# A limit on outstanding indirect DMAs from the gpsimd queue: the token scatters into the expert order and the gathers of expert rows back

A Trainium2 kernel in raw Bass, reviewed for correctness before it was run.

## The reference

~~~python
import numpy as np
import jax
import jax.numpy as jnp
def _softmax(x, axis=-1):
    return jax.nn.softmax(x, axis=axis)
def _gelu(x):
    return jax.nn.gelu(x, approximate=True)
def _silu(x):
    return jax.nn.silu(x)
def _sigmoid(x):
    return jax.nn.sigmoid(x)
def _layernorm(x, axis=-1, eps=1e-05):
    m = jnp.mean(x, axis=axis, keepdims=True)
    v = jnp.var(x, axis=axis, keepdims=True)
    return (x - m) / jnp.sqrt(v + eps)
def _scatter_add(tgt, idx, src, axis=0):
    return tgt.at[idx].add(src)
def _segment_sum(src, seg, n):
    return jax.ops.segment_sum(src, seg, n)
kernel_name = 'mk_prb_d1_jaxref_r8_bf7ebf'
def setup_inputs(seed: int=0):
    np.random.seed(seed)
    _w = jnp.asarray
    def _L0_attn_setup():
        import jax, jax.numpy as jnp
        import numpy as np
        DIM = 256
        STATE = 64
        DT_RANK = 128
        CHUNK = 64
        key = jax.random.key(seed)
        ks = jax.random.split(key, 8)
        B, L, D, N, R = (4, 256, DIM, STATE, DT_RANK)
        x = jax.random.normal(ks[0], (B, L, D), dtype=jnp.float32)
        norm_w = jnp.ones((D,), jnp.float32)
        norm_b = jnp.zeros((D,), jnp.float32)
        x_proj_w = jax.random.normal(ks[1], (R + 2 * N, D), jnp.float32) * (1.0 / np.sqrt(D))
        dt_proj_w = jax.random.normal(ks[2], (D, R), jnp.float32) * (1.0 / np.sqrt(R))
        dt_proj_b = jax.random.normal(ks[3], (D,), jnp.float32) * 0.01
        A_log = jnp.log(jnp.tile(jnp.arange(1, N + 1, dtype=jnp.float32)[None, :], (D, 1)))
        D_param = jnp.ones((D,), jnp.float32)
        out_proj_w = jax.random.normal(ks[4], (D, D), jnp.float32) * (1.0 / np.sqrt(D))
        return {'x': x, 'norm_w': norm_w, 'norm_b': norm_b, 'x_proj_w': x_proj_w, 'dt_proj_w': dt_proj_w, 'dt_proj_b': dt_proj_b, 'A_log': A_log, 'D_param': D_param, 'out_proj_w': out_proj_w}
    _L0_attn_in = _L0_attn_setup()
    def _L0_ffn_setup():
        import jax, jax.numpy as jnp
        import numpy as np
        from jax import lax
        HIDDEN = 256
        N_EXPERTS = 64
        TOP_K = 6
        N_GROUP = 8
        TOPK_GROUP = 4
        MOE_INTER = 128
        SHARED_INTER = 512
        ROUTED_SCALE = 2.5
        def relu2(x):
            r = jax.nn.relu(x)
            return r * r
        def _route(x2d, gate_w, gate_bias):
            T = x2d.shape[0]
            logits = jnp.einsum('th,eh->te', x2d.astype(jnp.float32), gate_w.astype(jnp.float32))
            scores = jax.nn.sigmoid(logits)
            scores_b = scores + gate_bias[None, :]
            grp = scores_b.reshape(T, N_GROUP, N_EXPERTS // N_GROUP)
            grp_score = lax.top_k(grp, 2)[0].sum(axis=-1)
            _, gidx = lax.top_k(grp_score, TOPK_GROUP)
            gmask = jax.nn.one_hot(gidx, N_GROUP, dtype=jnp.float32).sum(axis=1)
            emask = jnp.repeat(gmask, N_EXPERTS // N_GROUP, axis=1)
            masked = jnp.where(emask > 0, scores_b, -jnp.inf)
            _, eidx = lax.top_k(masked, TOP_K)
            w = jnp.take_along_axis(scores, eidx, axis=1)
            w = w / (w.sum(axis=-1, keepdims=True) + 1e-20) * ROUTED_SCALE
            route_w = jnp.zeros((T, N_EXPERTS), jnp.float32).at[jnp.arange(T)[:, None], eidx].set(w)
            return route_w
        key = jax.random.key(seed)
        ks = jax.random.split(key, 7)
        s_h = 1.0 / np.sqrt(HIDDEN)
        s_i = 1.0 / np.sqrt(MOE_INTER)
        s_s = 1.0 / np.sqrt(SHARED_INTER)
        return {'hidden_states': jax.random.normal(ks[0], (2, 64, HIDDEN), jnp.float32), 'gate_w': jax.random.normal(ks[1], (N_EXPERTS, HIDDEN), jnp.float32) * s_h, 'gate_bias': jax.random.normal(ks[2], (N_EXPERTS,), jnp.float32) * 0.1, 'w_up_shared': jax.random.normal(ks[3], (HIDDEN, SHARED_INTER), jnp.float32) * s_h, 'w_down_shared': jax.random.normal(ks[4], (SHARED_INTER, HIDDEN), jnp.float32) * s_s, 'w1_experts': jax.random.normal(ks[5], (N_EXPERTS, HIDDEN, MOE_INTER), jnp.float32) * s_h, 'w2_experts': jax.random.normal(ks[6], (N_EXPERTS, MOE_INTER, HIDDEN), jnp.float32) * s_i}
    _L0_ffn_in = _L0_ffn_setup()
    _d = {'L0_attn_x': _L0_attn_in['x'], 'L0_attn_norm_w': _L0_attn_in['norm_w'], 'L0_attn_norm_b': _L0_attn_in['norm_b'], 'L0_attn_x_proj_w': _L0_attn_in['x_proj_w'], 'L0_attn_dt_proj_w': _L0_attn_in['dt_proj_w'], 'L0_attn_dt_proj_b': _L0_attn_in['dt_proj_b'], 'L0_attn_A_log': _L0_attn_in['A_log'], 'L0_attn_D_param': _L0_attn_in['D_param'], 'L0_attn_out_proj_w': _L0_attn_in['out_proj_w'], 'L0_ffn_gate_w': _L0_ffn_in['gate_w'], 'L0_ffn_gate_bias': _L0_ffn_in['gate_bias'], 'L0_ffn_w_up_shared': _L0_ffn_in['w_up_shared'], 'L0_ffn_w_down_shared': _L0_ffn_in['w_down_shared'], 'L0_ffn_w1_experts': _L0_ffn_in['w1_experts'], 'L0_ffn_w2_experts': _L0_ffn_in['w2_experts']}
    _x0 = _d['L0_attn_x']
    _d['L0_attn_x'] = jax.random.normal(jax.random.fold_in(jax.random.key(seed), 1), (2, 1024, 256), dtype=_x0.dtype)
    del _x0
    return _d
def reference(L0_attn_x, L0_attn_norm_w, L0_attn_norm_b, L0_attn_x_proj_w, L0_attn_dt_proj_w, L0_attn_dt_proj_b, L0_attn_A_log, L0_attn_D_param, L0_attn_out_proj_w, L0_ffn_gate_w, L0_ffn_gate_bias, L0_ffn_w_up_shared, L0_ffn_w_down_shared, L0_ffn_w1_experts, L0_ffn_w2_experts):
    def _L0_attn_ref(x, norm_w, norm_b, x_proj_w, dt_proj_w, dt_proj_b, A_log, D_param, out_proj_w):
        import jax, jax.numpy as jnp
        import numpy as np
        DIM = 256
        STATE = 64
        DT_RANK = 128
        CHUNK = 64
        B, L, D = x.shape
        N = STATE
        mu = jnp.mean(x, axis=-1, keepdims=True)
        var = jnp.var(x, axis=-1, keepdims=True)
        xn = (x - mu) / jnp.sqrt(var + 1e-05) * norm_w + norm_b
        proj = xn @ x_proj_w.T
        R = dt_proj_w.shape[1]
        delta, B_ssm, C_ssm = jnp.split(proj, [R, R + N], axis=-1)
        delta = jax.nn.softplus(delta @ dt_proj_w.T + dt_proj_b)
        A = -jnp.exp(A_log)
        c_idx = jnp.arange(L) % CHUNK
        C_used = C_ssm[:, c_idx, :]
        def step(h, inp):
            dt, b, xt, c = inp
            dA = jnp.exp(dt[:, :, None] * A)
            h = dA * h + dt[:, :, None] * b[:, None, :] * xt[:, :, None]
            y = jnp.einsum('bdn,bn->bd', h, c)
            return (h, y)
        h0 = jnp.zeros((B, D, N), x.dtype)
        xs = (jnp.moveaxis(delta, 1, 0), jnp.moveaxis(B_ssm, 1, 0), jnp.moveaxis(xn, 1, 0), jnp.moveaxis(C_used, 1, 0))
        _, ys = jax.lax.scan(step, h0, xs)
        y = jnp.moveaxis(ys, 0, 1)
        return (y + x * D_param) @ out_proj_w.T
    def _L0_ffn_ref(hidden_states, gate_w, gate_bias, w_up_shared, w_down_shared, w1_experts, w2_experts):
        import jax, jax.numpy as jnp
        import numpy as np
        from jax import lax
        HIDDEN = 256
        N_EXPERTS = 64
        TOP_K = 6
        N_GROUP = 8
        TOPK_GROUP = 4
        MOE_INTER = 128
        SHARED_INTER = 512
        ROUTED_SCALE = 2.5
        def relu2(x):
            r = jax.nn.relu(x)
            return r * r
        def _route(x2d, gate_w, gate_bias):
            T = x2d.shape[0]
            logits = jnp.einsum('th,eh->te', x2d.astype(jnp.float32), gate_w.astype(jnp.float32))
            scores = jax.nn.sigmoid(logits)
            scores_b = scores + gate_bias[None, :]
            grp = scores_b.reshape(T, N_GROUP, N_EXPERTS // N_GROUP)
            grp_score = lax.top_k(grp, 2)[0].sum(axis=-1)
            _, gidx = lax.top_k(grp_score, TOPK_GROUP)
            gmask = jax.nn.one_hot(gidx, N_GROUP, dtype=jnp.float32).sum(axis=1)
            emask = jnp.repeat(gmask, N_EXPERTS // N_GROUP, axis=1)
            masked = jnp.where(emask > 0, scores_b, -jnp.inf)
            _, eidx = lax.top_k(masked, TOP_K)
            w = jnp.take_along_axis(scores, eidx, axis=1)
            w = w / (w.sum(axis=-1, keepdims=True) + 1e-20) * ROUTED_SCALE
            route_w = jnp.zeros((T, N_EXPERTS), jnp.float32).at[jnp.arange(T)[:, None], eidx].set(w)
            return route_w
        orig_shape = hidden_states.shape
        x2d = hidden_states.reshape(-1, HIDDEN)
        shared = jnp.einsum('ti,ih->th', relu2(jnp.einsum('th,hi->ti', x2d, w_up_shared)), w_down_shared)
        route_w = _route(x2d, gate_w, gate_bias)
        h = jnp.einsum('th,ehi->tei', x2d, w1_experts)
        a = relu2(h) * route_w[:, :, None].astype(x2d.dtype)
        routed = jnp.einsum('tei,eih->th', a, w2_experts)
        return (shared + routed).reshape(orig_shape)
    x = L0_attn_x
    xn = _layernorm(x, axis=-1)
    x = x + _L0_attn_ref(xn, L0_attn_norm_w, L0_attn_norm_b, L0_attn_x_proj_w, L0_attn_dt_proj_w, L0_attn_dt_proj_b, L0_attn_A_log, L0_attn_D_param, L0_attn_out_proj_w) + _L0_ffn_ref(xn, L0_ffn_gate_w, L0_ffn_gate_bias, L0_ffn_w_up_shared, L0_ffn_w_down_shared, L0_ffn_w1_experts, L0_ffn_w2_experts)
    return x
_drawn_inputs = setup_inputs
def setup_inputs(seed=0):
    import zlib
    import numpy as np
    out = dict(_drawn_inputs(seed))
    spreads = {'L0_attn_norm_w': (1.0, 0.2), 'L0_attn_norm_b': (0.0, 0.1), 'L0_attn_D_param': (1.0, 0.6)}
    factors = {'L0_attn_dt_proj_b': 8.0}
    for name, (base, spread) in spreads.items():
        noise = np.random.default_rng([zlib.crc32(name.encode()), seed]).standard_normal(out[name].shape)
        drawn = base * np.exp(spread * noise) if base else spread * noise
        out[name] = jnp.asarray(drawn.astype(out[name].dtype))
    for name, factor in factors.items():
        out[name] = (out[name] * factor).astype(out[name].dtype)
    return out
~~~

## The kernel before

This version passed the check below.

Parts that the change does not touch are left out, as marked.

~~~python
import numpy as np
import concourse.bass as bass
from concourse import mybir
from contextlib import ExitStack
P = 128
T = 2048
NBATCH = 2
L = T // NBATCH
D = 256
N = 64
RANK = 128
PERIOD = 64
EXPERTS, TOPK, GROUPS, TOPG = 64, 6, 8, 4
INTER, SHARED = 128, 512
SCALE = 2.5
EPS = 1e-5
BIG = 1e30
TT = T // P
BLK = 8
CH = D // BLK
PAIRS = CH // 2
SL = NBATCH * PAIRS
GRP = 8
PRE = 1
NPRE = PRE * SL
LATE = (BLK - 1) * SL + 7
COMB = 2
ON_PE = 4
EARLY = 16
MBUF = 3
NPAIR = 80
SLOTS = SL // 2 * (BLK - 1 - PRE)
REST = 14
FIRST = 2
DEFER = 0
NMT = 2 * NPAIR
NXT = NMT
DLEAD, GLEAD, ULEAD = 2, 4, 3
SUB = 4
NPK = 4
NGS = 4
GSLEAD = 8
YPART = {1: (0, 6), 3: (6, 11), 5: (11, 16)}
assert LATE == (BLK - 1) * SL + GSLEAD - 1 and NMT >= (T * TOPK + EXPERTS * (P - 1)) // P
PARTS = 3
ROWS = PARTS * 2 * SUB
RING = 18
def state_space_and_experts(nc, x, xprojT, dtT, vecs, A_l, outT, gateT, gbias, w_up, w_down, w_exp, out):
    f32, bf16 = mybir.dt.float32, mybir.dt.bfloat16
    i32, u32 = mybir.dt.int32, mybir.dt.uint32
    ALU, ACT, AX = mybir.AluOpType, mybir.ActivationFunctionType, mybir.AxisListType
    ctx = ExitStack()
    with ctx:
        def sb(name, shape, dt=f32):
            return ctx.enter_context(nc.sbuf_tensor(name, shape, dt))
        def sem(name):
            return ctx.enter_context(nc.semaphore(name))
        pk_d = nc.dram_tensor("pk_d", (NBATCH * D // (2 * SUB), P, 512), bf16, kind="Internal").ap()
        xg_d = nc.dram_tensor("xg_d", (NXT * P, D), f32, kind="Internal").ap()
        xs_d = nc.dram_tensor("xs_d", (T, D), f32, kind="Internal").ap()
        yg_d = nc.dram_tensor("yg_d", (NMT * P, D), f32, kind="Internal").ap()
        g_d = nc.dram_tensor("g_d", (D, NBATCH, L), f32, kind="Internal").ap()
        ys_d = nc.dram_tensor("ys_d", (D, NBATCH, L), f32, kind="Internal").ap()
        map_d = nc.dram_tensor("map_d", (2 * P, 1), u32, kind="Internal").ap()
        X = sb("X", [P, TT, D])
        XN = sb("XN", [P, TT, D])
        xnT = sb("xnT", [P, 2, T])
        vec = sb("vec", [P, 2, 4])
        wn = sb("wn", [P, TT, TOPK])
        slot = sb("slot", [P, TOPK, TT], i32)
        emap = sb("emap", [1, 2 * P], u32)
        ident = sb("ident", [P, P])
        Aneg = sb("Aneg", [P, P + PAIRS])
        Acur = sb("Acur", [P, NBATCH, PAIRS])
        B2 = sb("B2", [P, T])
        CB = sb("CB", [P, NBATCH, PERIOD, 32])
        H = sb("H", [P, 2 * GRP, L])
        U = sb("U", [P, 4, L])
        GS = sb("GS", [P, 2, L])
        PK = sb("PK", [P, NPK, 512], bf16)
        sel = sb("sel", [P, SUB, P], bf16)
        YS = sb("YS", [P, 2, P])
        XG = sb("XG", [P, MBUF, 2, D])
        WE = sb("WE", [P, MBUF, 2, 2 * INTER + D])
        W1 = WE[:, :, :, 0:2 * INTER].rearrange("p a u (k i) -> p a u k i", k=2)
        W2 = WE[:, :, :, 2 * INTER:]
        XT = sb("XT", [P, 2, 2, P])
        RL = sb("RL", [P, 2, P])
        AS = sb("AS", [P, 2, P])
        YO = sb("YO", [P, MBUF, 2, D])
        ps = ctx.enter_context(nc.psum_tensor("ps", [P, 8, 512], f32))
# ... lines 92 to 119 left out
        OH = [H[:, 8 + k // 2, k % 2 * 512:(k % 2 + 1) * 512].bitcast(bf16) for k in range(TOPK)]
# ... lines 121 to 136 left out
        nwt = sb("nwt", [P, 2, TT])
        rtmp = sb("rtmp", [P, 2, TT])
        s_x = [sem(f"x_loaded{c}") for c in range(4)]
        w_in = sem("w_in")
        bias_in = sem("bias_in")
        alog_in = sem("alog_in")
        wend_in = sem("wend_in")
        wsh_in = sem("wsh_in")
        x_again = sem("x_again")
        sh_mm = sem("sh_mm")
        sh_copied = sem("sh_copied")
        xs_stored = sem("xs_stored")
        zeros_stored = sem("zeros_stored")
        zero_set = sem("zero_set")
        consts = sem("consts")
        gate_exp = sem("gate_exp")
        stats_ready = sem("stats_ready")
        sqrt_ready = sem("sqrt_ready")
        xn_ready = sem("xn_ready")
        job_done = sem("job_done")
        xnT_evac = sem("xnT_evac")
        xn2T_evac = sem("xn2T_evac")
        logits_mm = sem("logits_mm")
        act_evac = sem("act_evac")
        dve_evac = sem("dve_evac")
        proj_mm = sem("proj_mm")
        a_exp = sem("a_exp")
        z_ready = sem("z_ready")
        exp_ready = sem("exp_ready")
        ln_ready = sem("ln_ready")
        dt_done = sem("dt_done")
        g_done = sem("g_done")
        first_t = sem("first_part_of_dt")
        first_g = sem("first_part_of_g")
        rest_t = sem("rest_of_dt")
        rest_g = sem("rest_of_g")
        second_t = sem("second_part_of_dt")
        second_g = sem("second_part_of_g")
        split_t = sem("split_of_dt")
        split_g = sem("split_of_g")
        xn2_ready = sem("xn2_ready")
        oh_sc = sem("oh_sc")
        wn_summed = sem("wn_summed")
        pos_ready = sem("pos_ready")
        parts_stored = sem("parts_stored")
        oh_ready = sem("oh_ready")
        prefix_mm = sem("prefix_mm")
        map_ready = sem("map_ready")
        map_stored = sem("map_stored")
        map_loaded = sem("map_loaded")
        slots_ready = sem("slots_ready")
        scattered = sem("scattered")
        chain = sem("chain")
        pchain = sem("pchain")
        aneg_ready = sem("aneg_ready")
        dt_bcast = sem("dt_bcast")
        g_bcast = sem("g_bcast")
        a_ready = sem("a_ready")
        g_used = sem("g_used")
        u_pool = sem("u_pool")
        scan_done = sem("scan_done")
        y_filled = sem("y_filled")
        y_evac = sem("y_evac")
        moe_T = sem("moe_T")
        moe_xT = sem("moe_xT")
        moe_L1 = sem("moe_L1")
        moe_relu = sem("moe_relu")
        moe_sq = sem("moe_sq")
        moe_L2 = sem("moe_L2")
        moe_out = sem("moe_out")
        dwo_ready = sem("dwo_ready")
        y_turned = sem("y_turned")
        up_mm = sem("up_mm")
        up_relu = sem("up_relu")
        up_sq = sem("up_sq")
        fin_mm = sem("fin_mm")
        fin_free = sem("fin_free")
        comb = sem("comb")
        scaled_ident = sem("scaled_ident")
        rows_summed = sem("rows_summed")
        out_ready = sem("out_ready")
        s_acur = [sem(f"decay_rates_loaded{b}") for b in range(2)]
        s_pk = [sem(f"parts_loaded{n}") for n in range(NPK)]
        s_gs = [sem(f"g_rows_loaded{n}") for n in range(NGS)]
        g_stored = sem("g_stored")
        g_copied = sem("g_copied")
        ga_bcast = sem("ga_bcast")
        s_we = [sem(f"experts_loaded{b}") for b in range(MBUF)]
        sel_ready = sem("sel_ready")
        s_ys = [sem(f"y_stored{b}") for b in range(2)]
        s_mx = [sem(f"moe_loaded{b}") for b in range(MBUF)]
        s_mo = [sem(f"moe_stored{b}") for b in range(MBUF)]
        s_y = [sem(f"y_{k}_loaded") for k in ("first_half", "second_half", "last_block", "last_groups")]
        s_g = [sem(f"rows_gathered{b}") for b in range(RING)]
        s_os = [sem(f"out_stored{b}") for b in range(2)]
        def row(n):
            n %= RING
            return WE[:, n // 4, n % 4 // 2, n % 2 * D:(n % 2 + 1) * D] if n < 12 else XG[:, (n - 12) // 2, n % 2, :]
        def at_least_0(value):
            return max(value, 0) if isinstance(value, int) else value
        def vector_tile(i):
            return i < NPRE or i >= LATE or i % 4 == 3
        def on_gpsimd(it, c):
# ... lines 240 to 278 left out
        PAIR_SLOT = [n for n in range(FIRST, SLOTS - 2) if (n - FIRST) % REST != REST - 1][:NPAIR]
        assert len(PAIR_SLOT) == NPAIR
        def pair_in(n):
            return PAIR_SLOT.index(n) if n in PAIR_SLOT else None
        def pairs_until(n):
            return sum(a <= n for a in PAIR_SLOT)
# ... lines 285 to 291 left out
        JOBS = ([(kind, 2 * g + h, who) for g in range(4) for kind, who in (("xn2T", "dve"), ("xnT", "act")) for h in range(2)]
# ... lines 293 to 297 left out
        JN = {(k, q): n for n, (k, q, _) in enumerate(JOBS)}
# ... lines 299 to 303 left out
        SH_FIRST, SH_LAST = 12, 24
# ... lines 305 to 309 left out
        def _(sp):
# ... lines 311 to 361 left out
                store_parts(q, 0, split_t, first_t, second_t)
            for q in range(2):
                store_parts(q, 1, split_g, first_g, second_g)
            sp.wait_ge(parts_stored, 16 * 12)
            sp.wait_ge(zeros_stored, 16 * 11)
            for n in range(NPK - 1):
                load_sub(0, n)
            store_zeros(7, NXT // 8)
            sp.wait_ge(aneg_ready, 2)
            load_rates(0, 0)
            sp.wait_ge(map_ready, 1)
            for c in range(2):
                sp.dma_start(map_d[c * P:(c + 1) * P, :],
                             mapv[:, c:c + 1]).then_inc(map_stored, 16)
            sp.wait_ge(map_stored, 32)
            sp.dma_start(emap[:, :], map_d.rearrange("a b -> b a")).then_inc(map_loaded, 16)
            sp.wait_ge(map_loaded, 16)
            for q in range(2, 4):
                store_parts(q, 0, split_t, first_t, second_t)
            for q in range(2, 4):
                store_parts(q, 1, split_g, first_g, second_g)
            sp.wait_ge(parts_stored, 16 * 24)
            sp.wait_ge(g_stored, 16 * 4)
            def load_inputs(p):
                sp.dma_start(XG[:, p % MBUF, :, :],
                             xg_d[p * 2 * P:(p + 1) * 2 * P, :].rearrange("(u p) d -> p u d", p=P))\
                    .then_inc(s_mx[p % MBUF], 16)
            def experts_of(p):
                return [sp.value_load(emap[0:1, bass.ds(p * 2 + u, 1)], min_val=0, max_val=EXPERTS - 1)
                        for u in range(2)]
            def load_weights(es, p):
                for u in range(2):
                    sp.dma_start(WE[:, p % MBUF, u, :],
                                 w_exp[bass.ds(es[u], 1)].rearrange("e p n -> (e p) n")).then_inc(s_we[p % MBUF], 16)
            def store_group(F, blk, s):
                par = s // GRP % 2
                sp.wait_ge(y_evac, F + 1)
                b, half = (s // PAIRS), (s // GRP) % 2
                for d2 in range(2):
                    dst = ys_d.rearrange("(k w g q) b (r c) -> k w b q r g c", k=BLK, w=2, q=2, r=PERIOD)
                    dst = dst[bass.ds(blk, 1), half, b, d2].rearrange("k r g c -> (k r) g c")
                    src = YS[d2:P - 1 + d2:2, par, :].rearrange("r (g c) -> r g c", g=GRP)
                    sp.dma_start(dst, src).then_inc(s_ys[par], 16)
            def body(it, moe):
                for s in range(SL):
                    if it == 0 and s == 20:
                        sp.wait_ge(sh_copied, TT)
                        sp.dma_start(xs_d.rearrange("(k p) d -> p k d", p=P), X[:, :, :]).then_inc(xs_stored, 16)
                    if it == BLK - 2 and s == 0:
                        sp.dma_start(XN[:, :, :], xs_d.rearrange("(k p) d -> p k d", p=P)).then_inc(x_again, 16)
                    if it == PRE and s == 2 * FIRST - 4:
                        sp.wait_ge(scattered, 16 * TT * TOPK)
                        for p in range(MBUF):
                            load_inputs(p)
                            load_weights(experts_of(p), p)
                    if s % PAIRS == 0:
                        if not beyond(it, s + PAIRS):
                            sp.wait_ge(scan_done, it * SL + s)
                            load_rates(it + s // PAIRS, 1 - s // PAIRS)
                    if s % SUB == 0:
                        q = s // SUB + NPK - 1
                        if not beyond(it, q * SUB):
                            sp.wait_ge(dt_bcast, it * SL + (q - NPK + 1) * SUB + 1)
                            load_sub(it + q // (SL // SUB), q % (SL // SUB))
                    c = s + GSLEAD
                    if not beyond(it, c) and g_rows_dma(it, c):
                        n = by_gpsimd(it, c - 2 * NGS)
                        sp.wait_ge(xs_stored, 16)
                        if not isinstance(n, int) or it * SL + c - 2 * NGS >= NPRE:
                            sp.wait_ge(u_pool, n + 3)
                        load_g(it + c // SL, c % SL)
                    if s % GRP == GRP - 1:
                        F = it * 4 + s // GRP - 1
                        if not (isinstance(F, int) and F < 0):
                            ps_, pblk = ((s - GRP), it) if s >= GRP else (s - GRP + SL, it - 1)
                            store_group(F, pblk, ps_)
                    if it == BLK - 1 and s == 2 * GRP - 1:
                        sp.wait_ge(u_pool, by_gpsimd(BLK, 0) + 2)
                        for par in range(2):
                            sp.wait_ge(s_ys[par], 32 * ((BLK - 1) * 2))
                        sp.dma_start(yT[:, 0, :, :], ys_d[0:P, :, :]).then_inc(s_y[0], 16)
                        sp.dma_start(yT[0:P - CH, 1, :, :], ys_d[P:D - CH, :, :]).then_inc(s_y[1], 16)
                    if it == BLK - 1 and s == 26:
                        for par in range(2):
                            sp.wait_ge(s_ys[par], 32 * (BLK * 2 - 1))
                        sp.dma_start(yT[P - CH:, 1, 0, :], ys_d[D - CH:D, 0, :]).then_inc(s_y[2], 16)
                    if moe and s % 2 == 1:
                        n = (it - PRE) * (SL // 2) + s // 2
                        done, taken = pair_in(n - 2), pair_in(n)
                        if done is not None and done + MBUF < NPAIR:
                            es = experts_of(done + MBUF)
                            sp.wait_ge(moe_L2, done + 2)
                            load_weights(es, done + MBUF)
                        if taken is not None and taken + MBUF < NPAIR:
                            sp.wait_ge(moe_T, taken + 1)
                            load_inputs(taken + MBUF)
                        if done is not None:
                            sp.wait_ge(moe_out, done + 3)
                            sp.dma_start(yg_d[done * 2 * P:(done + 1) * 2 * P, :].rearrange("(u p) d -> p u d", p=P),
                                         YO[:, done % MBUF, :, :]).then_inc(s_mo[done % MBUF], 16)
            for it in range(PRE):
                body(it, False)
            for it in range(PRE, BLK - 1):
# ... lines 465 to 467 left out
            sp.dma_start(yT[P - CH:P - CH // 2, 1, 1, :], ys_d[D - CH:D - CH // 2, 1, :]).then_inc(s_y[3], 16)
            store_group(BLK * 4 - 1, BLK - 1, SL - GRP)
            sp.wait_ge(s_ys[1], 32 * (BLK * 2))
            sp.dma_start(yT[P - CH // 2:, 1, 1, :], ys_d[D - CH // 2:D, 1, :]).then_inc(s_y[3], 16)
            for k in range(TT):
                sp.wait_ge(out_ready, k + 1)
                sp.dma_start(out[k * P:(k + 1) * P, :], XN[:, k, :]).then_inc(s_os[k % 2], 16)
            for par in range(2):
                sp.wait_ge(s_os[par], 16 * TT // 2)
            for par in range(MBUF):
                sp.wait_ge(s_mo[par], 16 + 16 * len(range(par, NPAIR, MBUF)))
                sp.wait_ge(s_mx[par], 16 * len(range(par, NPAIR, MBUF)))
                sp.wait_ge(s_we[par], 32 * len(range(par, NPAIR, MBUF)))
        @block.gpsimd
        def _(pool):
            nc.gpsimd.memset(CB[:, :, :, :], 0.0).then_inc(zero_set, 1)
            nc.gpsimd.memset(ident[:, :], 0.0).then_inc(pchain, 1)
            nc.gpsimd.memset(sel[:, :, :], 0.0).then_inc(pchain, 1)
            pool.wait_ge(pchain, 1)
            nc.gpsimd.affine_select(out=ident[:, :], in_=ident[:, :], compare_op=ALU.not_equal, fill=1.0,
                                    base=0, pattern=[[-1, P]], channel_multiplier=1).then_inc(consts, 1)
            nc.gpsimd.memset(tri, 1.0).then_inc(pchain, 1)
            nc.gpsimd.memset(ltri, 1.0).then_inc(pchain, 1)
            nc.gpsimd.memset(onesb, 1.0).then_inc(consts, 1)
            nc.gpsimd.memset(YS[:, 0, 0:1], 0.0).then_inc(u_pool, 2)
            nc.gpsimd.memset(YS[:, 0, 1:2], 0.0).then_inc(moe_L2, 1)
            nc.gpsimd.memset(YS[:, 0, 2:3], 0.0).then_inc(moe_out, 2)
            for par in range(MBUF):
                nc.gpsimd.memset(YS[:, 0, 3 + par:4 + par], 0.0).then_inc(s_mo[par], 16)
            nc.gpsimd.iota(iota_e, pattern=[[1, EXPERTS]], base=0, channel_multiplier=0,
                           allow_small_or_imprecise_dtypes=True).then_inc(consts, 1)
            nc.gpsimd.iota(pid, pattern=[[P, 2]], base=0, channel_multiplier=1,
                           allow_small_or_imprecise_dtypes=True).then_inc(consts, 1)
            pool.wait_ge(pchain, 4)
            tv = tri.rearrange("p (g h) -> p g h", g=GROUPS)
            nc.gpsimd.affine_select(out=tv, in_=tv, compare_op=ALU.is_gt, fill=0.0, base=0,
                                    pattern=[[1, GROUPS], [-1, GROUPS]], channel_multiplier=0)\
                .then_inc(consts, 1)
            nc.gpsimd.affine_select(out=ltri, in_=ltri, compare_op=ALU.is_gt, fill=0.0, base=0,
                                    pattern=[[1, P]], channel_multiplier=-1).then_inc(consts, 1)
            pool.wait_ge(consts, 6)
            for a in range(PARTS):
                for g in range(4):
                    pool.wait_ge(sel_ready, 4 * a + g)
                    v = sel[32 * g:32 * g + 32, :, :].rearrange("p j (h n) -> p j h n", h=2)
                    nc.gpsimd.affine_select(out=v, in_=v, compare_op=ALU.not_equal, fill=1.0, base=-2 * SUB * a,
                                            pattern=[[-2, SUB], [-1, 2], [0, N]], channel_multiplier=1)\
                        .then_inc(sel_ready, 1)
            pool.wait_ge(sel_ready, 4 * PARTS)
            def scatter(n):
                k, t = n // TT, n % TT
                pool.indirect_dma_start(xg_d, bass.IndirectOffsetOnAxis(ap=slot[:, k, t:t + 1].bitcast(u32), axis=0),
                                        XN[:, t, :], None).then_inc(scattered, 16)
            def body(it):
                for s in range(SL):
                    c = s + GLEAD
                    if not beyond(it, c) and on_gpsimd(it, c):
                        rows = gslot[dma_slot(c)] if g_rows_dma(it, c) else GS[:, act_slot(c), :]
                        if g_rows_dma(it, c):
                            pool.wait_ge(s_gs[dma_slot(c)], (by_dma(it, c) - dma_slot(c)) * 32 // NGS + 32)
                        else:
                            pool.wait_ge(g_copied, 2 * by_act(it, c) + 2)
                        pool.wait_ge(scan_done, it * SL + c - 3)
                        b = c // PAIRS % NBATCH
                        nc.gpsimd.tensor_tensor(U[:, c % 4, :], rows, B2[:, b * L:(b + 1) * L],
                                                ALU.mult).then_inc(u_pool, 1)
                    i = it * SL + c - NPRE
                    if 0 <= i < 4 * (DEFER // 3) and i % 4 != 2:
                        scatter(TT * TOPK - DEFER + i // 4 * 3 + min(i % 4, 2))
                    n = it * SL + c - (LATE - EARLY)
                    if n == 0:
                        for par in range(MBUF):
                            pool.wait_ge(s_mo[par], 16 + 16 * len(range(par, NPAIR, MBUF)))
                    if 0 <= n < EARLY:
                        gather(n)
            def gather(n):
                t, k = n // TOPK, n % TOPK
                if t >= 3 and k < ON_PE:
                    pool.wait_ge(rows_summed, t - 2)
                elif t >= 3:
                    pool.wait_ge(comb, added(t - 3, k))
                pool.indirect_dma_start(row(n), None, yg_d,
                                        bass.IndirectOffsetOnAxis(ap=slot[:, k, t:t + 1].bitcast(u32), axis=0))\
                    .then_inc(s_g[n % RING], 16)
            def weight(k):
                pool.wait_ge(oh_ready, TOPK)
                if k >= 2:
                    pool.wait_ge(wn_summed, k - 1)
                nc.gpsimd.tensor_tensor(weighted[k % 2], OH[k], sc, ALU.mult).then_inc(oh_sc, 1)
            for k in range(TOPK):
                weight(k)
            pool.wait_ge(slots_ready, 1)
            pool.wait_ge(zeros_stored, 16 * (NXT // 8 + 4))
            for n in range(TT * TOPK - DEFER):
                scatter(n)
            for it in range(PRE):
                body(it)
            for it in range(PRE, BLK - 1):
                body(it)
            body(BLK - 1)
            for n in range(EARLY, TT * TOPK):
                gather(n)
        @block.scalar
        def _(act):
            act.wait_ge(stats_ready, 1)
            nc.scalar.activation(rstd[:, :, :], rtmp[:, :, :], ACT.Sqrt).then_inc(sqrt_ready, 1)
            for t in range(TT):
                act.wait_ge(xn_ready, t + 1)
                nc.scalar.activation(XN2[:, t, :], XN[:, t, :], ACT.Copy, scale=rstd[:, 1, t:t + 1]).then_inc(xn2_ready, 1)
            for q in range(8):
                act.wait_ge(job_done, JN["xnT", q] + 1)
                h, g4 = q % 2, q // 2
                nc.scalar.copy(xnT[:, h, 512 * g4:512 * g4 + 512], ps[:, job_bank(JN["xnT", q]), :])\
                    .then_inc(act_evac, 1)
            for q in range(4):
                n = JN["dpre", q]
                act.wait_ge(job_done, n + 1)
                nc.scalar.copy(dpre[:, 512 * q:512 * q + 512], ps[:, job_bank(n), :]).then_inc(act_evac, 1)
            def log_of_one_plus(q):
                act.wait_ge(exp_ready, q + 1)
                if q >= 2:
                    act.wait_ge(g_stored, 16 * 2)
                nc.scalar.activation(l_t[q % 2], e_t[q], ACT.Ln, bias=1.0).then_inc(ln_ready, 1)
            def exp_of(q):
                act.wait_ge(z_ready, q + 1)
                nc.scalar.activation(e_t[q], e_t[q], ACT.Exp).then_inc(exp_ready, 1)
            def first_part(q, kind):
                act.wait_ge(g_done if kind else dt_done, q + 1)
                if q >= 2:
                    act.wait_ge(parts_stored, 16 * 12)
                nc.scalar.copy(prt3[q % 2][:, 2 * kind, :], upper(l_t[q % 2] if kind else z_t[q]))\
                    .then_inc(first_g if kind else first_t, 1)
            def second_part(q, kind):
# ... lines 601 to 691 left out
            def body(it, moe):
                for s in range(SL):
# ... lines 694 to 698 left out
                    n = (it - PRE) * (SL // 2) + i
                    done, middle, taken = ((pair_in(n - k) if moe and s % 2 == 0 else None) for k in (2, 1, 0))
                    if done is not None:
                        outputs(done)
                    if middle is not None:
                        m = middle + 1
                        act.wait_ge(moe_L1, m)
# ... lines 706 to 709 left out
                        nc.scalar.activation(AS[:, :, :], RL[:, :, :], ACT.Square).then_inc(moe_sq, 1)
                    if taken is not None:
                        act.wait_ge(moe_T, taken + 1)
                        nc.scalar.copy(XT[:, :, :, :].rearrange("p u k t -> p (u k t)"), ps[:, 6, :]).then_inc(moe_xT, 1)
# ... lines 714 to 749 left out
        def _(dve):
# ... lines 751 to 755 left out
            V = nc.vector
# ... lines 757 to 764 left out
            link(ins)
            link(V.tensor_scalar(rtmp[:, 0, :], mv[:, :, 1], EPS, None, ALU.add))
            link(V.reciprocal(nwt[:, 0, :], rtmp[:, 0, :]))
            link(V.tensor_tensor(nwt[:, 0, :], nwt[:, 0, :], mv[:, :, 1], ALU.mult))
            V.tensor_scalar(rtmp[:, 1, :], nwt[:, 0, :], EPS, None, ALU.add).then_inc(stats_ready, 1)
            dve.wait_ge(sqrt_ready, 1)
            link(V.reciprocal(rstd[:, :, :], rstd[:, :, :]))
# ... lines 772 to 775 left out
            for k in range(TT):
                V.tensor_scalar(XN[:, k, :], X[:, k, :], mv[:, k, 0:1], rstd[:, 0, k:k + 1],
                                ALU.subtract, ALU.mult).then_inc(xn_ready, 1)
            dve.wait_ge(w_in, 80)
# ... lines 780 to 785 left out
            def steps_of_two(h):
                two = (2 * h, 2 * h + 1)
                for q in two:
# ... lines 789 to 791 left out
                    for c in range(2):
                        n = JN["dt", 2 * q + c]
                        dve.wait_ge(job_done, n + 1)
                        V.tensor_scalar(z_t[q][:, 512 * c:512 * c + 512], ps[:, job_bank(n), :], vec[:, h, 2:3], None, ALU.add)\
                            .then_inc(dve_evac, 1)
                    dve.wait_ge(dve_evac, evac_no(n))
                    V.scalar_tensor_tensor(e_t[q], z_t[q], -1.0, z_t[q], ALU.mult, ALU.min).then_inc(z_ready, 1)
                for q in two:
                    b = q % 2
                    dve.wait_ge(exp_ready, q + 1)
                    if q >= 2:
                        dve.wait_ge(second_g, q - 1)
                    link(V.tensor_scalar(u_t[b], e_t[q], 1.0, None, ALU.add))
                    link(V.scalar_tensor_tensor(u_t[b], u_t[b], -1.0, e_t[q], ALU.add, ALU.subtract))
                for q in two:
# ... lines 807 to 836 left out
            g1, g2, g3, gs, pen = (small[:, 128 * n:128 * n + 128] for n in range(5))
            link(V.tensor_scalar(sc, sc, 1.0, None, ALU.add))
            link(V.reciprocal(sc, sc))
            dve.wait_ge(first_t, 2)
            dve.wait_ge(second_t, 2)
            link(V.tensor_tensor(t64(scb), t64(sc), bias_b.unsqueeze(1).broadcast_to((P, TT, EXPERTS)), ALU.add))
            dve.wait_ge(a_exp, 1)
            V.tensor_scalar(Aneg[:, 0:P], Aneg[:, 0:P], -1.0, None, ALU.mult).then_inc(aneg_ready, 1)
            V.memset(Aneg[:, P:], 0.0).then_inc(aneg_ready, 1)
            bc8 = lambda a: a.unsqueeze(2).broadcast_to((P, P, 8))
# ... lines 847 to 864 left out
            link(V.tensor_scalar(pen, g2, TOPG - 0.5, BIG, ALU.is_lt, ALU.mult))
            link(V.tensor_scalar(pen, pen, -BIG, None, ALU.add))
            link(V.tensor_tensor(t8(scb), t8(scb), bc8(pen), ALU.add))
            top = g1.rearrange("p (t e) -> p t e", e=8)
# ... lines 869 to 879 left out
            dve.wait_ge(g_stored, 16 * 2)
            for k in range(TOPK):
                V.tensor_tensor(t64(OH[k]), iob, idf[:, :, k:k + 1].broadcast_to((P, TT, EXPERTS)),
                                ALU.is_equal).then_inc(oh_ready, 1)
            for k in range(TOPK):
                dve.wait_ge(oh_sc, k + 1)
                V.tensor_reduce(wn[:, :, k], t64(weighted[k % 2]), AX.X, ALU.add).then_inc(wn_summed, 1)
            dve.wait_ge(wn_summed, TOPK)
            wsum = small[:, 640:656]
            link(V.tensor_reduce(wsum, wn[:, :, :], AX.X, ALU.add))
            link(V.tensor_scalar(wsum, wsum, 1e-20, None, ALU.add))
            link(V.reciprocal(wsum, wsum))
            link(V.tensor_scalar(wsum, wsum, SCALE, None, ALU.mult))
            link(V.tensor_tensor(wn[:, :, :], wn[:, :, :], wsum.unsqueeze(2).broadcast_to((P, TT, TOPK)), ALU.mult))
            dve.wait_ge(act_evac, evac_no(JN["prefix", 3]))
            run = t64(rb)
# ... lines 896 to 903 left out
            V.memset(one, 1.0)
            link(V.tensor_scalar(nt, run[:, TT - 1, :], float(P - 1), None, ALU.add))
            link(V.tensor_copy(nti, nt))
            link(V.tensor_scalar(nti, nti, 7, None, ALU.logical_shift_right))
            link(V.tensor_copy(nt, nti))
            link(V.tensor_tensor_scan(incl, one, nt, 0.0, ALU.mult, ALU.add))
            link(V.tensor_tensor(nt, incl, nt, ALU.subtract))
            link(V.tensor_scalar(nt, nt, float(P), None, ALU.mult))
            V.tensor_tensor(t64(pos), t64(pos), nt.unsqueeze(1).broadcast_to((P, TT, EXPERTS)), ALU.add).then_inc(pos_ready, 1)
            for c in range(2):
                link(V.tensor_scalar(one, incl, pid[:, c:c + 1], None, ALU.is_le))
                link(V.tensor_reduce(small[:, 810 + c:811 + c], one, AX.X, ALU.add))
            link(V.tensor_scalar(small[:, 810:812], small[:, 810:812], float(EXPERTS - 1), None, ALU.min))
            V.tensor_copy(mapv[:, :], small[:, 810:812]).then_inc(map_ready, 1)
            dve.wait_ge(pos_ready, 1)
            def summed(k, src):
                return V.tensor_reduce(rc[:, 256 + 16 * k:272 + 16 * k], t64(src), AX.X, ALU.add)
            for k in range(TOPK):
                link(V.tensor_tensor(weighted[k % 2], OH[k], pos, ALU.mult))
                link(summed(k, weighted[k % 2]))
            V.tensor_copy(slot[:, :, :], rc[:, 256:256 + 96].rearrange("p (k t) -> p k t", k=TOPK))\
                .then_inc(slots_ready, 1)
            dve.wait_ge(zeros_stored, 16 * (NXT // 8 + 4))
# ... lines 927 to 972 left out
            def combine(t, k):
                n = t * TOPK + k
                dve.wait_ge(s_g[n % RING], 16 * (n // RING + 1))
                if t == 0 and k == ON_PE:
                    dve.wait_ge(x_again, 16)
                else:
                    dve.wait_ge(comb, added(t, k) - 1)
                V.scalar_tensor_tensor(XN[:, t, :], row(n), wn[:, t, k:k + 1], XN[:, t, :], ALU.mult, ALU.add)\
                    .then_inc(comb, 1)
            def two_of_a_row_block(s):
# ... lines 983 to 987 left out
            def add_sum(t):
                dve.wait_ge(rows_summed, t + 1)
                dve.wait_ge(comb, 3 * t + 2)
                V.tensor_tensor(XN[:, t, :], sums(t), XN[:, t, :], ALU.add).then_inc(comb, 1)
            for c in range(ULEAD):
                if c == 2:
# ... lines 994 to 1005 left out
            for t in range(TT):
                dve.wait_ge(fin_mm, t + 1)
                V.tensor_tensor(XN[:, t, :], ps[:, t % 7, 0:D], XN[:, t, :], ALU.add)\
                    .then_inc(out_ready, 1)
        @block.tensor
        def _(pe):
# ... lines 1012 to 1042 left out
            for n, (kind, q, _) in enumerate(JOBS):
# ... lines 1044 to 1054 left out
                if kind in ("xnT", "xn2T"):
                    if n == 0:
                        pe.wait_ge(consts, 1)
                    src = XN if kind == "xnT" else XN2
                    h, g4 = q % 2, q // 2
                    pe.wait_ge(xn_ready if kind == "xnT" else xn2_ready, 4 * g4 + 4)
# ... lines 1061 to 1087 left out
                else:
                    if q == 0:
                        pe.wait_ge(oh_ready, TOPK)
                        pe.wait_ge(consts, 6)
                    for k in range(TOPK):
                        ins = mm(bank, ltri if q < 2 else onesb, OH[k][:, 512 * (q % 2):512 * (q % 2) + 512],
                                 start=(k == 0), stop=(k == TOPK - 1))
                ins.then_inc(job_done, 1)
            for s in range(SH_FIRST, SH_LAST):
# ... lines 1097 to 1144 left out
            def body(it, moe):
                for s in range(SL):
                    i = s // 2
                    n = (it - PRE) * (SL // 2) + i
                    done, middle, taken = ((pair_in(n - k) if moe and s % 2 == 0 else None) for k in (2, 1, 0))
                    if not beyond(it, s + DLEAD):
                        bcast_dt(it, s + DLEAD)
# ... lines 1152 to 1158 left out
                    if s % 2 == 1:
                        for k, c in copies(it, s):
                            bcast_ga(it, c, k)
                    if done is not None:
                        second_layer(done, pairs_until(n - 1))
                    if middle is not None:
                        c = s + 3 - s % 4
                        pe.wait_ge(g_used, 2 * by_vector(it, c) + 1 + s % 4 // 2)
# ... lines 1167 to 1172 left out
                        ins.then_inc(moe_L1, 1)
                    if taken is not None:
                        pe.wait_ge(s_mx[taken % MBUF], taken // MBUF * 16 + 16)
                        pe.wait_ge(moe_out, pairs_until(n - 2) + 2)
# ... lines 1177 to 1180 left out
                    F = it * 4 + s // GRP - 1
# ... lines 1182 to 1193 left out
            def add_row(t, k):
                n = t * TOPK + k
                if n == 0:
                    pe.wait_ge(moe_out, NPAIR + 2)
                if t and k == 0:
                    pe.wait_ge(comb, 3 * t)
                pe.wait_ge(scaled_ident, t * ON_PE + k + 1)
                pe.wait_ge(s_g[n % RING], 16 * (n // RING + 1))
                ins = mm(sums(t), scaled[(t * ON_PE + k) % len(scaled)], row(n), start=(k == 0), stop=(k == ON_PE - 1))
                if k == ON_PE - 1:
# ... lines 1204 to 1246 left out
def kernel(**inputs):
# ... lines 1248 to 1270 left out
    args = [nc.dram_tensor(k, v.shape, mybir.dt.from_np(v.dtype), kind="ExternalInput").ap() for k, v in arrays.items()]
    args.append(nc.dram_tensor("out_dram", (T, D), mybir.dt.float32, kind="ExternalOutput").ap())
# ... lines 1273 to 1276 left out
~~~

## The change

The change bounds how many indirect DMAs the gpsimd queue has outstanding at once, so that descriptors for at most `IN_FLIGHT = 2` scatters or gathers are pending. The scatters alternate between two completion semaphores, and each one first waits until the scatter two places earlier has landed. The gathers already signal one semaphore per ring slot, so each gather waits on the slot semaphore of the gather two places earlier. The sync engine now waits for both scatter semaphores before it reads the scattered rows.

~~~diff
--- before.py
+++ after.py
@@ -26,8 +26,9 @@
 LATE = (BLK - 1) * SL + 7
 COMB = 2
 ON_PE = 4
 EARLY = 16
+IN_FLIGHT = 2
 MBUF = 3
 NPAIR = 80
 SLOTS = SL // 2 * (BLK - 1 - PRE)
 REST = 14
@@ -184,9 +185,9 @@
         map_ready = sem("map_ready")
         map_stored = sem("map_stored")
         map_loaded = sem("map_loaded")
         slots_ready = sem("slots_ready")
-        scattered = sem("scattered")
+        scattered = [sem(f"scattered{b}") for b in range(IN_FLIGHT)]
         chain = sem("chain")
         pchain = sem("pchain")
         aneg_ready = sem("aneg_ready")
         dt_bcast = sem("dt_bcast")
@@ -409,9 +410,10 @@
                         sp.dma_start(xs_d.rearrange("(k p) d -> p k d", p=P), X[:, :, :]).then_inc(xs_stored, 16)
                     if it == BLK - 2 and s == 0:
                         sp.dma_start(XN[:, :, :], xs_d.rearrange("(k p) d -> p k d", p=P)).then_inc(x_again, 16)
                     if it == PRE and s == 2 * FIRST - 4:
-                        sp.wait_ge(scattered, 16 * TT * TOPK)
+                        for b in range(IN_FLIGHT):
+                            sp.wait_ge(scattered[b], 16 * TT * TOPK // IN_FLIGHT)
                         for p in range(MBUF):
                             load_inputs(p)
                             load_weights(experts_of(p), p)
                     if s % PAIRS == 0:
@@ -515,10 +517,12 @@
                         .then_inc(sel_ready, 1)
             pool.wait_ge(sel_ready, 4 * PARTS)
             def scatter(n):
                 k, t = n // TT, n % TT
+                if n >= IN_FLIGHT:
+                    pool.wait_ge(scattered[n % IN_FLIGHT], 16 * (n // IN_FLIGHT))
                 pool.indirect_dma_start(xg_d, bass.IndirectOffsetOnAxis(ap=slot[:, k, t:t + 1].bitcast(u32), axis=0),
-                                        XN[:, t, :], None).then_inc(scattered, 16)
+                                        XN[:, t, :], None).then_inc(scattered[n % IN_FLIGHT], 16)
             def body(it):
                 for s in range(SL):
                     c = s + GLEAD
                     if not beyond(it, c) and on_gpsimd(it, c):
@@ -545,8 +549,11 @@
                 if t >= 3 and k < ON_PE:
                     pool.wait_ge(rows_summed, t - 2)
                 elif t >= 3:
                     pool.wait_ge(comb, added(t - 3, k))
+                if n >= IN_FLIGHT:
+                    landed = n - IN_FLIGHT
+                    pool.wait_ge(s_g[landed % RING], 16 * (landed // RING + 1))
                 pool.indirect_dma_start(row(n), None, yg_d,
                                         bass.IndirectOffsetOnAxis(ap=slot[:, k, t:t + 1].bitcast(u32), axis=0))\
                     .then_inc(s_g[n % RING], 16)
             def weight(k):
~~~

## The check

The check is the build for the chip, then a run in the instruction-level simulator with its race detector on. The run must end, and the outputs must be finite and agree with the reference within bounds. The ways it can end:

A. it passes
B. a data race: two accesses to the same memory (SBUF, PSUM or DRAM) that nothing orders, a PSUM bank conflict among them
C. a semaphore race: a wait that different increments can meet, or an increment or clear that is not ordered with a wait and can change what the wait sees
D. deadlock or hang: instructions wait on each other for ever, whether the build finds the cycle, the simulator stops, or the run times out
E. NaN or inf turns up in an output or on the way
F. wrong values: finite, but they differ from the reference by more than the check allows
G. a read of memory that was never written or still holds another tile's data, or an access out of bounds
H. the build refuses the kernel: no space, an operand or instruction that the hardware rules do not allow, or a check of the builder such as low-precision accumulation
I. the chip stops the program with an error

## The review, before the run

**Scatter counts.** `TT * TOPK` is 96 and `DEFER` is 0, so `scatter(n)` runs for n = 0..95 in order, and the deferred branch in `body` never fires. Each of `scattered[0]` and `scattered[1]` gets 48 increments of 16, which is 768. The sync engine waits for `16 * TT * TOPK // IN_FLIGHT` = 1536 // 2 = 768 on each, so both totals are exact.

**Scatter throttle.** Before scatter n the pool waits for `scattered[n % IN_FLIGHT]` to reach `16 * (n // IN_FLIGHT)`.
- For n = 2 this is 16 on semaphore 0, which only scatter 0 can supply.
- For n = 95 it is 16·47 = 752 on semaphore 1, and scatters 1, 3, …, 93 are 47 DMAs.
- Each wait asks for the whole sum issued so far on that semaphore. No later DMA on it is in flight, so partial completions of two DMAs cannot mix to meet the wait. The Trainium skill's page "DMA: Bandwidth & Descriptors" warns of that case; the alternation avoids it.

**Gather throttle.** Gather n ≥ 2 waits on `s_g[landed % RING]` for `16 * (landed // RING + 1)` with `landed = n - 2`.
- The next gather on that slot is `landed + 18` = n + 16, not yet issued. Every increment counted comes from `landed` and its predecessors on the slot.
- n = 2 waits for slot 0 at 16. n = 20 waits for slot 0 at 32, which gathers 0 and 18 supply. n = 95 has `landed` = 93, slot 3, value 96, and gathers 3, 21, 39, 57, 75, 93 are six.
- The waits of PE and DVE on `s_g[n % RING]` use the same absolute values and remain valid.

**Deadlock.** This is the place to trust least, because the pool now blocks in the middle of its stream.
- A throttle wait depends only on a DMA the pool has already issued. That DMA's inputs were ready at issue, since `slots_ready` and `zeros_stored` are waited for before the scatters. It needs no later pool instruction.
- Gathers 0..15 sit inside `body` at global steps 211..226 and may delay a `U` tile. Consumers wait on `u_pool`, so the delay propagates without closing a cycle.
- Gather 18 waits for `rows_summed` ≥ 1, which sums the rows of gathers 0..3, then for gather 16. Both were issued before it. For k ≥ 4, the `comb` wait refers to block t − 3, also issued long before.
- The sync engine waits for the scatters at `it == PRE`, while the pool issues them all before its own `body(0)`. That order existed before.

**Buffers used again.** Scatters read `XN` and `slot` and write `xg_d`, and they may now finish later.
- `XN` is reloaded from `xs_d` by the sync engine at `it == BLK - 2`. That follows its wait on both semaphores in program order.
- `load_inputs` reads `xg_d` after the same waits.
- `zeros_stored` still orders the zero fill before the scatters.
- Ring rows in `WE` and `XG` keep their old guards: the `s_mo` wait at n = 0 and `rows_summed` or `comb` from t = 3. The new wait is additional and removes none.

**Slower pool.** Work on `U` in `body` is guarded by `scan_done`, `g_copied` and `s_gs`, and its readers wait on `u_pool`. The sync engine skips the `u_pool` wait only for tiles below `NPRE`, and `vector_tile` assigns those to the vector engine. Later timing therefore exposes no unguarded reuse in the code shown.

**Names and build.**
- Every visible use of `scattered` is now indexed. A missed use in the omitted lines would break the build, but nothing shown suggests one.
- The added `b` loop in the sync `body` shadows nothing used there.
- One more semaphore takes the kernel's own count from about 131 to 132, against the 256 on the core, of which some are reserved.
- Back-to-back waits already appear elsewhere, for example `s_gs` followed by `scan_done`.

**Numerics, shapes and uninitialised reads.** The operands, access patterns and order of all transfers and arithmetic are unchanged.

Chances: A 94%, B 1.5%, C 1%, D 1.5%, E 0.2%, F 0.5%, G 0.3%, H 0.8%, I 0.2%.

Forecast: A

## The result

The version passed the check.

## An earlier try

An earlier version of this change failed with a semaphore race:

~~~text
SemaphoreRace: Pool (I-3593) waits for semaphore $152 scattered >= 16, which can be met by Pool (I-3587) (incremented it to 16) and also by Pool (I-3590) (incremented it to 32): on hardware the wait may pass after either.
~~~

From that version to this one:

~~~diff
--- before.py
+++ after.py
@@ -180,19 +180,19 @@
         wn_summed = sem("wn_summed")
         pos_ready = sem("pos_ready")
         parts_stored = sem("parts_stored")
         oh_ready = sem("oh_ready")
         prefix_mm = sem("prefix_mm")
         map_ready = sem("map_ready")
         map_stored = sem("map_stored")
         map_loaded = sem("map_loaded")
         slots_ready = sem("slots_ready")
-        scattered = sem("scattered")
+        scattered = [sem(f"scattered{b}") for b in range(IN_FLIGHT)]
         chain = sem("chain")
         pchain = sem("pchain")
         aneg_ready = sem("aneg_ready")
         dt_bcast = sem("dt_bcast")
         g_bcast = sem("g_bcast")
         a_ready = sem("a_ready")
         g_used = sem("g_used")
         u_pool = sem("u_pool")
         scan_done = sem("scan_done")
@@ -405,19 +405,20 @@
                     sp.dma_start(dst, src).then_inc(s_ys[par], 16)
             def body(it, moe):
                 for s in range(SL):
                     if it == 0 and s == 20:
                         sp.wait_ge(sh_copied, TT)
                         sp.dma_start(xs_d.rearrange("(k p) d -> p k d", p=P), X[:, :, :]).then_inc(xs_stored, 16)
                     if it == BLK - 2 and s == 0:
                         sp.dma_start(XN[:, :, :], xs_d.rearrange("(k p) d -> p k d", p=P)).then_inc(x_again, 16)
                     if it == PRE and s == 2 * FIRST - 4:
-                        sp.wait_ge(scattered, 16 * TT * TOPK)
+                        for b in range(IN_FLIGHT):
+                            sp.wait_ge(scattered[b], 16 * TT * TOPK // IN_FLIGHT)
                         for p in range(MBUF):
                             load_inputs(p)
                             load_weights(experts_of(p), p)
                     if s % PAIRS == 0:
                         if not beyond(it, s + PAIRS):
                             sp.wait_ge(scan_done, it * SL + s)
                             load_rates(it + s // PAIRS, 1 - s // PAIRS)
                     if s % SUB == 0:
                         q = s // SUB + NPK - 1
@@ -512,21 +513,21 @@
                     pool.wait_ge(sel_ready, 4 * a + g)
                     v = sel[32 * g:32 * g + 32, :, :].rearrange("p j (h n) -> p j h n", h=2)
                     nc.gpsimd.affine_select(out=v, in_=v, compare_op=ALU.not_equal, fill=1.0, base=-2 * SUB * a,
                                             pattern=[[-2, SUB], [-1, 2], [0, N]], channel_multiplier=1)\
                         .then_inc(sel_ready, 1)
             pool.wait_ge(sel_ready, 4 * PARTS)
             def scatter(n):
                 k, t = n // TT, n % TT
                 if n >= IN_FLIGHT:
-                    pool.wait_ge(scattered, 16 * (n - IN_FLIGHT + 1))
+                    pool.wait_ge(scattered[n % IN_FLIGHT], 16 * (n // IN_FLIGHT))
                 pool.indirect_dma_start(xg_d, bass.IndirectOffsetOnAxis(ap=slot[:, k, t:t + 1].bitcast(u32), axis=0),
-                                        XN[:, t, :], None).then_inc(scattered, 16)
+                                        XN[:, t, :], None).then_inc(scattered[n % IN_FLIGHT], 16)
             def body(it):
                 for s in range(SL):
                     c = s + GLEAD
                     if not beyond(it, c) and on_gpsimd(it, c):
                         rows = gslot[dma_slot(c)] if g_rows_dma(it, c) else GS[:, act_slot(c), :]
                         if g_rows_dma(it, c):
                             pool.wait_ge(s_gs[dma_slot(c)], (by_dma(it, c) - dma_slot(c)) * 32 // NGS + 32)
                         else:
                             pool.wait_ge(g_copied, 2 * by_act(it, c) + 2)
~~~

## Why

**The two tries decide the main point.** They differ only in the scatter semaphore. Both aim at two outstanding scatters, and both contain the gather throttle.

The earlier try waited for `16 * (n - IN_FLIGHT + 1)` on one shared `scattered`. The first throttled scatter is n = 2, the only one whose wait value is 16. By then scatters 0 and 1 were both in flight, each adding 16 to the same count. Either could bring the count to 16, and the tool named both incrementers, one reaching 16 and the other 32. The author's formula assumed that a count of 16 comes from scatter 0 alone, and nothing guarantees that.

**Why the split holds.** Scatter n now waits on `scattered[n % IN_FLIGHT]` for `16 * (n // IN_FLIGHT)`. Scatter 2 asks semaphore 0 for 16, and only scatter 0 has been issued on it, because scatter 1 adds to semaphore 1. Scatter 95 asks semaphore 1 for 752, which is the sum of the 47 odd scatters 1 to 93. In every trip the value is everything issued so far on that semaphore, so no proper subset of those DMAs can meet it. At most one scatter per semaphore is ever outstanding.

**The totals.** `DEFER` is 0, so exactly 96 scatters are issued, 48 per semaphore. The sync engine waits for `16 * TT * TOPK // IN_FLIGHT`, which is 768 on each. Both waits precede `load_inputs` in its stream and precede the reload of `XN` at `it == BLK - 2`. Waiting on semaphore 0 alone would have left the writes of scatter 95, the last one, to `xg_d` unordered with the loads (not run).

**The gathers.** These already had one semaphore per ring slot. Gather n waits for `16 * (landed // RING + 1)` with `landed = n - 2`. The next gather on that slot is n + 16 and comes later in the pool's stream, so again the wait is for all that has been issued there. The older guards against overwriting a row still in use, `rows_summed` and `comb`, are untouched.

**No cycle.** In the pool's stream each throttle wait follows the DMA it waits for, two positions earlier. That DMA has been issued and needs no later pool instruction. A value one step too high, `16 * (n // IN_FLIGHT + 1)`, would have made scatter 0's successor on the semaphore wait for its own increment (not run).

**Small slips that the constants hide (not run).** `IN_FLIGHT` must divide 96. With 5 the sync engine would ask for 1536 // 5 = 307 on every semaphore, while four of them receive 19 increments, 304 in all, and the wait would never end. With `IN_FLIGHT` above `RING` = 18, a later gather on the same slot would already be issued at the wait, so the wait would no longer be for all that has been issued there; that gather's own guard, `rows_summed` or `comb`, would already have required the earlier one to land, and the throttle wait would limit nothing.

**What is not settled.** The version before the change also passed without this limit on outstanding DMAs, so the runs do not show that a limit was needed or what it costs. The earlier try's printed failure concerns the scatters only. The gather throttle rests on the passing run and on the counting above.

## On a chip

The simulator pass does not show whether two outstanding indirect DMAs keep the descriptor rings within their space, nor what the added waits on the gpsimd queue cost in time. The Trainium skill's page "Debugging Trainium Hangs" lists too many descriptors for the SBUF carveout on the Pool queue as a cause of hangs; that a limit of two is the right one rests on nothing shown.

## The review in hindsight

The forecast was right. The step that decided it was: "Each wait asks for the whole sum issued so far on that semaphore. No later DMA on it is in flight, so partial completions of two DMAs cannot mix to meet the wait." That is the property the earlier try lacked, and the review checked it with numbers at n = 2 and n = 95. It made the same check for the ring slots, showing that the next gather on a slot is n + 16 and not yet issued. It also matched the sync engine's 768 to the 48 increments per semaphore.

One gap is real but did not matter here. The totals were called exact for `IN_FLIGHT` = 2, and the review did not say that the division gives the right total only when `IN_FLIGHT` divides 96.

## What to carry to other kernels

When a change limits outstanding DMAs by waiting on an intermediate value of a semaphore, list every DMA that may be in flight on that semaphore at the wait. Check that its value is the sum of all increments issued so far on that semaphore; if a later DMA in flight can supply part of the count, the wait does not identify which transfer landed. One semaphore per in-flight position, chosen by n modulo the limit, is a way to get that property when each DMA waits for the one before it on its semaphore, and a final wait on each of those semaphores for its total then covers every DMA.
